# A change to a kernel

A Trainium2 kernel in Tile for eight cores. Each change is traced through the code before it is run; then its result is given, and at the end why.

## The inputs

From the reference program:

~~~python
kernel_name = 'mk_pixart_seq_d2_seqx_r8_ae5c6a'
~~~

The reference program's inputs, by name, type and shape, before any split over the cores:

~~~text
x: bfloat16 [4, 512, 128]
cond_1024: bfloat16 [4, 128]
ctx_1024: bfloat16 [4, 77, 128]
L0_xcond_ln_gamma: bfloat16 [128]
L0_xcond_ln_beta: bfloat16 [128]
L0_xcond_Wq: bfloat16 [128, 128]
L0_xcond_Wk: bfloat16 [128, 128]
L0_xcond_Wv: bfloat16 [128, 128]
L0_xcond_router_W: bfloat16 [384, 3]
L0_xcond_router_b: bfloat16 [3]
L0_xcond_e_w1: bfloat16 [3, 384, 256]
L0_xcond_e_b1: bfloat16 [3, 256]
L0_xcond_e_w2: bfloat16 [3, 256, 128]
L0_xcond_e_b2: bfloat16 [3, 128]
L0_xcond_gate_w1: bfloat16 [384, 128]
L0_xcond_gate_b1: bfloat16 [128]
L0_xcond_gate_w2: bfloat16 [128, 128]
L0_xcond_gate_b2: bfloat16 [128]
L0_xcond_out_w: bfloat16 [128, 128]
L0_xcond_out_b: bfloat16 [128]
L1_xcond_W_mod: bfloat16 [128, 768]
L1_xcond_b_mod: bfloat16 [768]
L1_xcond_W_qkv: bfloat16 [128, 384]
L1_xcond_b_qkv: bfloat16 [384]
L1_xcond_W_proj: bfloat16 [128, 128]
L1_xcond_b_proj: bfloat16 [128]
L1_xcond_W_qc: bfloat16 [128, 128]
L1_xcond_b_qc: bfloat16 [128]
L1_xcond_W_kvc: bfloat16 [128, 256]
L1_xcond_b_kvc: bfloat16 [256]
L1_xcond_W_cproj: bfloat16 [128, 128]
L1_xcond_b_cproj: bfloat16 [128]
L1_xcond_W_mlp1: bfloat16 [128, 512]
L1_xcond_b_mlp1: bfloat16 [512]
L1_xcond_W_mlp2: bfloat16 [512, 128]
L1_xcond_b_mlp2: bfloat16 [128]
~~~

## The kernel

This version passes the check below.

~~~python
import concourse.tile as tile
import concourse.bass as bass
from concourse import mybir
from concourse.libnrt import (
    PhysicalAddress,
    get_dma_mask_from_physical,
    logical_to_physical_core_id,
)
FP = mybir.dt.float32
BF = mybir.dt.bfloat16
A = mybir.ActivationFunctionType
O = mybir.AluOpType
X = mybir.AxisListType.X
XY = mybir.AxisListType.XY
ENG = mybir.EngineType
_B3 = ("core_a", "core_b")
SET_EXP = "natural_log_exp_and_others"
SET_SILU = "silu_and_others"
SET_GELU = "gelu_apprx_tanh_and_others"
def input_shard_spec():
    return {
        "x": (_B3, "hbm", None),
        "cond_1024": (_B3, None),
        "ctx_1024": (_B3, None, None),
    }
def _phys(arm, r):
    return logical_to_physical_core_id(
        arm.logical - arm.logical % 8 + r, arm.node_id_4, trn_type="TRN2"
    )
def _mask(a, b):
    return get_dma_mask_from_physical(a, b) & 0xFFFF
def kernel(tc, ins, outs):
    nc = tc.nc
    out = outs[0]
    P0 = "L0_xcond_"
    P1 = "L1_xcond_"
    NS = mybir.DependencyInfo(mybir.DependencyClass.NoSync, mybir.DependencyReason.DATA)
    from contextlib import ExitStack
    with ExitStack() as es:
        sb = es.enter_context(tc.sbuf_pool(name="sb", bufs=1))
        def T(name, shape, dt=BF):
            return sb.tile(shape, dt, name=name, tag=name)
        V, S, G, PE = nc.vector, nc.scalar, nc.gpsimd, nc.tensor
        sy = nc.sync
        set_table = S.preload_act_table_set
        act = S.activation
        def mm(o, l, r, start=True, stop=True, chk=False):
            return PE.matmul(o, lhsT=l, rhs=r, start=start, stop=stop, skip_group_check=chk)
        xn_par = T("xn_par", [128, 256])
        gat = T("gat", [128, 8, 256])
        cc = es.enter_context(
            tc.collective(replica_groups=[list(range(8))], shared_outs=[xn_par[:], gat[:]], sems=2)
        )
        def load(eng, name, shape, src):
            t = T(name, shape)
            eng.dma_start(out=t[:], in_=src)
            return t
        def col(name):
            return ins[name].rearrange("(p o) -> p o", o=1)
        def row(name):
            return ins[name].rearrange("(o p) -> o p", o=1)
        x_sb = load(sy, "x_sb", [128, 2, 128], ins["x"][0].rearrange("(p t) f -> p t f", t=2))
        ctx = load(sy, "ctx", [77, 128], ins["ctx_1024"][0])
        gb = T("gb", [128, 2])
        sy.dma_start(out=gb[:, 0:1], in_=col(P0 + "ln_gamma"))
        sy.dma_start(out=gb[:, 1:2], in_=col(P0 + "ln_beta"))
        wk = load(sy, "wk", [128, 128], ins[P0 + "Wk"][:, :])
        wq = load(sy, "wq", [128, 128], ins[P0 + "Wq"][:, :])
        wv = load(sy, "wv", [128, 128], ins[P0 + "Wv"][:, :])
        w1 = [T("w1_%d" % k, [128, 3, 256]) for k in range(3)]
        def load_w1(k):
            sy.dma_start(out=w1[k][:], in_=ins[P0 + "e_w1"][:, k * 128 : k * 128 + 128, :].rearrange("e p r -> p e r"))
        load_w1(1)
        rw = load(sy, "rw", [128, 3, 3], ins[P0 + "router_W"].rearrange("(k p) e -> p k e", p=128))
        load_w1(2)
        load_w1(0)
        gw1 = load(sy, "gw1", [128, 3, 128], ins[P0 + "gate_w1"].rearrange("(k p) f -> p k f", p=128))
        w2 = T("w2", [128, 3, 2, 128])
        sy.dma_start(
            out=w2[:].rearrange("p e k h -> p e (k h)"),
            in_=ins[P0 + "e_w2"].rearrange("e (p k) h -> p e (k h)", k=2),
        )
        wmod = load(sy, "wmod", [128, 768], ins[P1 + "W_mod"][:, :])
        gw2 = load(sy, "gw2", [128, 128], ins[P0 + "gate_w2"][:, :])
        ow = load(sy, "ow", [128, 128], ins[P0 + "out_w"][:, :])
        wqkv = load(sy, "wqkv", [128, 384], ins[P1 + "W_qkv"][:, :])
        wproj = load(sy, "wproj", [128, 128], ins[P1 + "W_proj"][:, :])
        wcp = load(sy, "wcp", [128, 128], ins[P1 + "W_cproj"][:, :])
        wkvc = load(sy, "wkvc", [128, 256], ins[P1 + "W_kvc"][:, :])
        wqc = load(sy, "wqc", [128, 128], ins[P1 + "W_qc"][:, :])
        wm1 = load(sy, "wm1", [128, 512], ins[P1 + "W_mlp1"][:, :])
        wm2 = load(sy, "wm2", [128, 4, 128], ins[P1 + "W_mlp2"].rearrange("(p k) f -> p k f", k=4))
        es.enter_context(tc.manual_schedule(engines={ENG.PE, ENG.Activation, ENG.DVE, ENG.Pool}))
        set_table(SET_EXP)
        ones = T("ones", [128, 256])
        V.memset(ones[:], 1.0)
        ident = T("ident", [128, 128])
        G.affine_select(
            out=ident[:], in_=ones[:, :128], pattern=[[-1, 128]],
            compare_op=O.is_equal, fill=0.0, base=0, channel_multiplier=1,
        )
        eps5 = T("eps5", [128, 1], FP)
        V.memset(eps5[:], 1e-5)
        eps6 = T("eps6", [128, 1], FP)
        V.memset(eps6[:], 1e-6)
        vte = T("vte", [128, 78])
        V.memset(vte[:, 0:1], 0.0)
        cond_e = T("cond_e", [128, 78])
        V.memset(cond_e[:], 0.0)
        br2 = T("br2", [128, 384])
        V.memset(br2[:], 0.0)
        pn = T("pn", [128, 2, 79])
        V.memset(pn[:, :, 0:1], 1.0)
        V.memset(pn[:, :, 78:79], 1.0)
        onesm = T("onesm", [128, 128])
        V.memset(onesm[:], 1.0 / 128.0)
        ebase = T("ebase", [128, 6], FP)
        V.memset(ebase[:], 2.718281828459045)
        e0r = T("e0r", [128, 128])
        V.memset(e0r[:], 0.0)
        V.memset(e0r[0:1, :], 1.0)
        onez = T("onez", [128, 4, 32])
        V.memset(onez[:], 0.0)
        for j in range(4):
            V.memset(onez[:, j, 8 * j : 8 * j + 8], 1.0)
        cnd_b = T("cnd_b", [128, 1])
        G.dma_start(out=cnd_b[:], in_=ins["cond_1024"].rearrange("o p -> p o"))
        vw = T("vw", [79, 899])
        G.dma_start(out=vw[78:79, 768:771], in_=row(P0 + "router_b"))
        G.dma_start(out=vw[78:79, 0:768], in_=ins[P0 + "e_b1"].rearrange("(o e) r -> o (e r)", o=1))
        G.dma_start(out=vw[78:79, 771:899], in_=row(P0 + "gate_b1"))
        G.dma_start(out=br2[0:1, :], in_=ins[P0 + "e_b2"].rearrange("(o e) r -> o (e r)", o=1))
        brow = T("brow", [11, 128])
        brow2 = T("brow2", [6, 128])
        def bias_rows(t, lst):
            pos = 0
            for nm_, k in lst:
                G.dma_start(out=t[pos : pos + k, :], in_=ins[nm_].rearrange("(k p) -> k p", k=k))
                pos += k
        bias_rows(brow, ((P0 + "gate_b2", 1), (P0 + "out_b", 1), (P1 + "b_mod", 6), (P1 + "b_qkv", 3)))
        pp = es.enter_context(tc.psum_pool(name="pp", bufs=1))
        def pre(name, shape, dt=FP):
            return pp.tile(shape, dt, name=name, tag="pre", bufs=1)
        with tc.psum_pool(name="ps1", bufs=1) as ps:
            def cp(name, shape, dt=FP):
                return ps.tile(shape, dt, name=name, tag="c", bufs=2)
            def hp(name, shape, dt=FP):
                return ps.tile(shape, dt, name=name, tag="h", bufs=4)
            dum = ps.tile([128, 512], FP, name="dum", tag="dum", bufs=1)
            def dummyw(n):
                for _ in range(n):
                    mm(dum[:], onesm[:], ones[:].rearrange("p (o f) -> p o f", o=1).to_broadcast([128, 2, 256]),
                       True, True, True)
            def dum256(n):
                for _ in range(n):
                    mm(dum[:, 0:256], onesm[:], ones[:], True, True, True)
            dummyw(6)
            st = T("st", [128, 2, 6], FP)
            mv = T("mv", [128, 2, 2], FP)
            rs0 = T("rs0", [128, 2], FP)
            xh = T("xh", [128, 2, 128])
            for t in range(2):
                V.bn_stats(st[:, t, :], x_sb[:, t, :])
            for t in range(2):
                V.bn_aggr(mv[:, t, :], st[:, t, :])
            act(rs0[:], mv[:, :, 1], A.Ln, bias=eps5[:, 0:1])
            act(rs0[:], rs0[:], A.Exp, scale=-0.5)
            cst = T("cst", [128, 6], FP)
            cmv = T("cmv", [128, 2], FP)
            crs = T("crs", [128, 1], FP)
            chx = T("chx", [128, 128])
            V.bn_stats(cst[:77], ctx[:])
            cen = T("cen", [128, 128])
            V.tensor_scalar(cen[:], ident[:], -1.0 / 128.0, None, O.add)
            V.bn_aggr(cmv[:77], cst[:77])
            p_ct = pre("p_ct", [128, 77], BF)
            PE.transpose(p_ct[:, :], ctx[:, :], ident[:77, :77])
            dum256(1)
            ctxT = T("ctxT", [128, 77])
            S.copy(ctxT[:], p_ct[:])
            for t in range(2):
                V.tensor_scalar(
                    xh[:, t, :], x_sb[:, t, :], mv[:, t, 0:1], rs0[:, t : t + 1], O.subtract, O.mult
                )
            act(crs[:77], cmv[:77, 1:2], A.Ln, bias=eps6[:77, 0:1])
            p_k = hp("p_k", [128, 77])
            mm(p_k[:], wk[:], ctxT[:])
            p_nx = [cp("p_nx%d" % t, [128, 128], BF) for t in range(2)]
            PE.transpose(p_nx[0][:], xh[:, 0, :], ident[:])
            PE.transpose(p_nx[1][:], xh[:, 1, :], ident[:])
            p_wq = hp("p_wq", [128, 128], BF)
            PE.transpose(p_wq[:], wq[:], ident[:])
            kT0 = T("kT0", [128, 77])
            S.copy(kT0[:], p_k[:])
            act(crs[:77], crs[:77], A.Exp, scale=-0.5)
            wqT = T("wqT", [128, 128])
            S.copy(wqT[:], p_wq[:])
            cv = T("cv", [128, 3], FP)
            V.tensor_copy(cv[:, 0:2], gb[:])
            gam, bet, cnd = cv[:, 0:1], cv[:, 1:2], cv[:, 2:3]
            nxT = T("nxT", [128, 256])
            for t in range(2):
                V.tensor_scalar(nxT[:, t * 128 : t * 128 + 128], p_nx[t][:], gam, bet, O.mult, O.add)
            dum256(1)
            p_kq = hp("p_kq", [128, 77])
            mm(p_kq[:], wqT[:], kT0[:])
            p_vt = hp("p_vt", [128, 77])
            mm(p_vt[:], wv[:], ctxT[:])
            kq = T("kq", [128, 77])
            S.mul(kq[:], p_kq[:], 128.0 ** -0.5)
            V.tensor_copy(vte[:, 1:78], p_vt[:])
            p_sc = cp("p_sc", [128, 2, 128])
            for t in range(2):
                mm(p_sc[:, t, 0:77], nxT[:, t * 128 : t * 128 + 128], kq[:])
            nm = T("nm", [128, 2], FP)
            V.tensor_reduce(nm[:], p_sc[:, :, 0:77], axis=X, op=O.max, negate=True)
            V.tensor_copy(cond_e[:, 0:1], cnd_b[:])
            V.tensor_copy(cv[:, 2:3], cnd_b[:])
            sc = T("sc", [128, 1])
            sct = T("sct", [128, 2], FP)
            V.tensor_scalar(sct[:, 0:1], cnd, -80.0, None, O.max)
            pe_ = T("pe_", [128, 2, 77])
            dn = T("dn", [128, 2], FP)
            rd = T("rd", [128, 2], FP)
            for t in range(2):
                act(pe_[:, t, :], p_sc[:, t, 0:77], A.Exp, bias=nm[:, t : t + 1], accum_out=dn[:, t : t + 1])
            act(sct[:, 1:2], sct[:, 0:1], A.Exp, scale=-1.0)
            set_table(SET_SILU)
            pvA = hp("pvA", [128, 512])
            pvB = hp("pvB", [128, 512])
            def vwmm(s_, k, st_):
                mm(pvA[:78, 0:512], s_[:], w1[k][:, 0:2, :].rearrange("p e r -> p (e r)"), st_, not st_, True)
                mm(pvB[:78, 0:256], s_[:], w1[k][:, 2, :], st_, not st_, True)
                mm(pvB[:78, 256:259], s_[:], rw[:, k, :], False, not st_, True)
            vwmm(vte, 1, True)
            for t in range(2):
                V.reciprocal(rd[:, t : t + 1], dn[:, t : t + 1])
                V.tensor_scalar(pn[:, t, 1:78], pe_[:, t, :], rd[:, t : t + 1], None, O.mult)
            p_pt = cp("p_pt", [128, 256], BF)
            PE.transpose(p_pt[:79, 0:128], pn[:, 0, :], ident[:])
            vwmm(cond_e, 2, False)
            PE.transpose(p_pt[:79, 128:256], pn[:, 1, :], ident[:])
            V.tensor_copy(vw[0:78, 512:771], pvB[:78, 0:259])
            pnT = T("pnT", [79, 256])
            V.tensor_copy(pnT[:], p_pt[:79, :])
            V.tensor_copy(vw[0:78, 0:512], pvA[:78, :])
            w1v = w1[0][:].rearrange("p e (q two) -> p e two q", two=2)
            vwv = vw[:, 0:768].rearrange("p (e q two) -> p e two q", e=3, two=2)
            hT = {}
            def nx_part(e):
                hT[e] = hp("hT%d" % e, [128, 512])
                for k in range(2 if e < 3 else 1):
                    mm(hT[e][:, k * 256 : k * 256 + 256], w1v[:, e, k, :] if e < 3 else gw1[:, 0, :], nxT[:],
                       k == 0, False, True)
            def pn_part(e):
                for k in range(2 if e < 3 else 1):
                    mm(hT[e][:, k * 256 : k * 256 + 256], vwv[:, e, k, :] if e < 3 else vw[:, 771:899], pnT[:],
                       False, True, True)
            p_lg = cp("p_lg", [128, 2, 4])
            nx_part(2)
            for t in range(2):
                mm(p_lg[:, t, 0:3], nxT[:, t * 128 : t * 128 + 128], rw[:, 0, :], t == 0, False, True)
            nx_part(0)
            for t in range(2):
                mm(p_lg[:, t, 0:3], pnT[:, t * 128 : t * 128 + 128], vw[:, 768:771], False, True, True)
            pn_part(2)
            pn_part(0)
            pvC = cp("pvC", [128, 128])
            mm(pvC[:78, :], vte[:], gw1[:, 1, :], True, False)
            mm(pvC[:78, :], cond_e[:], gw1[:, 2, :], False, True)
            nx_part(1)
            pn_part(1)
            nx_part(3)
            rm = T("rm", [128, 2, 1], FP)
            V.tensor_reduce(rm[:].rearrange("p a b -> p (a b)"), p_lg[:, :, 0:3], axis=X, op=O.max, negate=True)
            rz = T("rz", [128, 2, 3], FP)
            V.tensor_tensor(rz[:], p_lg[:, :, 0:3], rm[:].to_broadcast([128, 2, 3]), O.add)
            rp = T("rp", [128, 2, 3], FP)
            G.tensor_tensor(rp[:], ebase[:].rearrange("p (a b) -> p a b", a=2), rz[:], O.pow)
            V.tensor_copy(vw[0:78, 771:899], pvC[:78, :])
            pn_part(3)
            V.tensor_scalar(sct[:, 1:2], sct[:, 1:2], 1.0, None, O.add)
            V.reciprocal(sct[:, 0:1], sct[:, 1:2])
            V.tensor_tensor(sc[:], cnd, sct[:, 0:1], O.mult)
            V.tensor_scalar(chx[:77], ctx[:], cmv[:77, 0:1], crs[:77], O.subtract, O.mult)
            mask = T("mask", [128, 4], FP)
            V.tensor_reduce(
                mask[:], ident[:].rearrange("p (i j d) -> p j i d", i=4, j=4), axis=XY, op=O.add
            )
            hS = T("hS", [128, 4, 512])
            for e in (2, 0, 1):
                act(hS[:, e, :], hT[e][:], A.Silu)
            act(hS[:, 3, 0:256], hT[3][:, 0:256], A.Silu)
            oe = [hp("oe%d" % t, [128, 384]) for t in range(2)]
            for t in range(2):
                mm(oe[t][:], e0r[:], br2[:], True, False, True)
            for e in (2, 0, 1):
                for t in range(2):
                    for k in range(2):
                        mm(oe[t][:, e * 128 : e * 128 + 128], hS[:, e, k * 256 + t * 128 : k * 256 + t * 128 + 128],
                           w2[:, e, k, :], False, e == 1 and k == 1, True)
                if e == 2:
                    p_xT = cp("p_xT", [128, 256], BF)
                    for t in range(2):
                        PE.transpose(p_xT[:, t * 128 : t * 128 + 128], x_sb[:, t, :], ident[:])
                    dummyw(1)
                elif e == 0:
                    dummyw(1)
            p_g = hp("p_g", [128, 256])
            mm(p_g[:], gw2[:], hS[:, 3, 0:256])
            p_bc = pre("p_bc", [128, 16], BF)
            PE.transpose(p_bc[:, 0:11], brow[:, :], ident[:11, :11])
            oeS = [T("oeS%d" % t, [128, 384]) for t in range(2)]
            xT = T("xT", [128, 256])
            S.copy(oeS[0][:], oe[0][:])
            S.copy(oeS[1][:], oe[1][:])
            rsum = T("rsum", [128, 2], FP)
            V.tensor_reduce(rsum[:], rp[:], axis=X, op=O.add)
            rr = T("rr", [128, 2, 1], FP)
            V.reciprocal(rr[:].rearrange("p a b -> p (a b)"), rsum[:])
            pr = T("pr", [128, 2, 3], FP)
            V.tensor_tensor(pr[:], rp[:], rr[:].to_broadcast([128, 2, 3]), O.mult)
            dg = T("dg", [128, 6, 128])
            def mkdg(t):
                for e in range(3):
                    V.tensor_scalar(dg[:, t * 3 + e, :], ident[:], pr[:, t, e : e + 1], 0.5, O.mult, O.mult)
            mkdg(0)
            V.tensor_copy(xT[:], p_xT[:])
            mkdg(1)
            bc = T("bc", [128, 16], FP)
            V.tensor_copy(bc[:, 0:11], p_bc[:, 0:11])
            hb = T("hb", [128, 2], FP)
            V.tensor_scalar(hb[:], bc[:, 0:2], 0.5, None, O.mult)
            p_mod = pre("p_mod", [128, 8])
            for j in range(6):
                mm(p_mod[:, j : j + 1], wmod[:, j * 128 : j * 128 + 128], sc[:], j == 0, True, True)
            dum256(2)
            p_r = cp("p_r", [128, 256])
            for t in range(2):
                for e in range(3):
                    mm(p_r[:, t * 128 : t * 128 + 128], oeS[t][:, e * 128 : e * 128 + 128],
                       dg[:, t * 3 + e, :], t == 0 and e == 0, e == 2, True)
            tg = T("tg", [128, 256], FP)
            act(tg[:], p_g[:], A.Tanh, scale=0.5, bias=hb[:, 0:1])
            set_table(SET_EXP)
            rS = T("rS", [128, 256])
            V.tensor_copy(rS[:], p_r[:])
            p_xc1 = cp("p_xc1", [128, 256])
            mm(p_xc1[:], cen[:], xT[:], True, False)
            dum256(1)
            p_r2 = hp("p_r2", [128, 256])
            mm(p_r2[:], ow[:], rS[:])
            tg1 = T("tg1", [128, 256], FP)
            V.tensor_scalar(tg1[:], tg[:], 1.0, None, O.add)
            y0 = T("y0", [128, 256])
            V.scalar_tensor_tensor(y0[:], p_r2[:], hb[:, 1:2], tg1[:], O.add, O.mult)
            mm(p_xc1[:], cen[:], y0[:], False, True)
            def ln_feat(name, xc, eps, alloc, fill):
                sq = T(name + "_sq", [128, 256])
                S.square(sq[:], xc)
                pv = alloc(name + "_pv", [128, 256])
                fill(1)
                mm(pv[:, 0:256], onesm[:], sq[:])
                fill(2)
                rs = T(name + "_rs", [128, 256], FP)
                act(rs[:], pv[:, 0:256], A.Ln, bias=eps[:, 0:1])
                act(rs[:], rs[:], A.Exp, scale=-0.5)
                xn = T(name + "_xn", [128, 256])
                return xn, rs
            xn1, rs1 = ln_feat("l1", p_xc1[:], eps6, cp, dum256)
            mod = T("mod", [128, 6], FP)
            V.tensor_tensor(mod[:], p_mod[:, 0:6], bc[:, 2:8], O.add)
            s1 = T("s1", [128, 2], FP)
            V.tensor_scalar(s1[:, 0:1], mod[:, 1:2], 1.0, None, O.add)
            V.tensor_scalar(s1[:, 1:2], mod[:, 4:5], 1.0, None, O.add)
            modb = T("modb", [128, 6])
            V.tensor_copy(modb[:], mod[:])
            gate_a = mod[:, 2:3]
            wqkvm = T("wqkvm", [128, 384])
            V.tensor_scalar(wqkvm[:], wqkv[:], s1[:, 0:1], None, O.mult)
            p_b = pre("p_b", [128, 8])
            mm(p_b[:, 0:1], wqkv[:, 0:128], modb[:, 0:1], True, True, True)
            mm(p_b[:, 1:2], wqkv[:, 256:384], modb[:, 0:1], False, True, True)
            dum256(2)
            bcol = T("bcol", [128, 2], FP)
            V.tensor_tensor(bcol[:, 0:1], p_b[:, 0:1], bc[:, 8:9], O.add)
            V.tensor_tensor(bcol[:, 1:2], p_b[:, 1:2], bc[:, 10:11], O.add)
            bqm = T("bqm", [128, 4], FP)
            V.tensor_scalar(bqm[:], mask[:], bcol[:, 0:1], None, O.mult)
            V.tensor_tensor(xn1[:], p_xc1[:], rs1[:], O.mult)
            vz = T("vz", [128, 4, 4, 4, 32])
            vcz = T("vcz", [128, 4, 4, 32])
            for c in range(2):
                G.memset(vz[:, c].rearrange("p b c d -> p (b c d)"), 0.0)
            bias_rows(brow2, ((P1 + "b_qc", 1), (P1 + "b_kvc", 2), (P1 + "b_proj", 1), (P1 + "b_cproj", 1),
                              (P1 + "b_mlp2", 1)))
            bm1 = T("bm1", [1, 512])
            G.dma_start(out=bm1[:], in_=row(P1 + "b_mlp1"))
            for arm in tc.SwitchCoreId([ENG.Pool], n=512):
                me = arm.logical % 8
                pd = _phys(arm, me ^ 1)
                cc.remote_dma(
                    xn_par[:], xn1[:], remote_sem=cc.sems[0], pid=PhysicalAddress.from_phys(pd).pnc,
                    routing_id=arm.pa.rid, dma_engine_mask=_mask(arm.pa.phys, pd),
                )
            for c in range(2, 4):
                G.memset(vz[:, c].rearrange("p b c d -> p (b c d)"), 0.0)
            G.memset(vcz[:].rearrange("p b c d -> p (b c d)"), 0.0)
            cc.wait_inc(cc.sems[0], 16, acquire=[xn_par[:]])
        ps = es.enter_context(tc.psum_pool(name="ps2", bufs=1, reuse_waits="tile"))
        def big(name, shape, dt=FP):
            return ps.tile(shape, dt, name=name, tag="big", bufs=3)
        xb = pre
        def accb(name, shape, dt=FP):
            return ps.tile(shape, dt, name=name, tag="acc", bufs=1)
        def vz_dst(tl, n, off):
            a = tl[:]
            return bass.AP(tensor=a.tensor, offset=a.offset + off,
                           ap=[[a.ap[0][0], n], [128, 4], [40, 4], [1, 8]])
        class Qm:
            def __init__(self, name, bcolv, bm, a, b):
                self.t, self.bcolv, self.bm, self.a, self.b = T(name, [128, 4, 256]), bcolv, bm, a, b
            def dve(self, j):
                V.tensor_scalar(self.t[:, j, :], self.a[:, 0:256], self.bcolv, mask[:, j : j + 1], O.add, O.mult)
            def act(self, j):
                S.activation(self.t[:, j, :], self.b[:, 0:256], A.Identity, scale=mask[:, j : j + 1],
                             bias=self.bm[:, j : j + 1])
        kT = [T("kT%d" % c, [128, 128]) for c in range(4)]
        def k_out(c, src):
            V.tensor_copy(kT[c][:], src)
        def v_out(c, src):
            V.tensor_copy(vz_dst(vz, 128, c * 512), src.rearrange("p (i j d) -> p i j d", i=4, j=4))
        pk0 = big("pk0", [128, 256])
        pqa = big("pqa", [128, 256])
        pqb = accb("pqb", [128, 256])
        pv0 = xb("pv0", [128, 256])
        qm = Qm("qm", bcol[:, 0:1], bqm, pqa, pqb)
        mm(pqb[:], wqkvm[:, 0:128], xn1[:])
        mm(pk0[:], wqkvm[:, 128:256], xn1[:])
        mm(pqa[:], wqkvm[:, 0:128], xn1[:])
        for c in range(2):
            mm(pv0[:, c * 128 : c * 128 + 128], xn1[:, c * 128 : c * 128 + 128], wqkvm[:, 256:384],
               c == 0, True, True)
        qm.act(1)
        k_out(0, pk0[:, 0:128])
        qm.dve(0)
        qm.dve(2)
        qm.dve(3)
        for c in range(2):
            v_out(c, pv0[:, c * 128 : c * 128 + 128])
        k_out(1, pk0[:, 128:256])
        class Attn:
            def __init__(self, name, q, kt, chunks, vsel, nk):
                self.name, self.q, self.kt, self.vsel, self.nk = name, q, kt, vsel, nk
                self.tiles = [(c, jp, ip) for c in chunks for jp in range(2) for ip in range(2)]
                self.nt = len(self.tiles)
                self.s, self.p, self.first = {}, {}, set()
            def S(self, n):
                c, jp, ip = self.tiles[n]
                nk = self.nk
                s_ = big("%s_s%d" % (self.name, n), [128, 2, 512])
                for ii in range(2):
                    i = ip * 2 + ii
                    mm(s_[:nk, ii, :], self.kt[c][32 * i : 32 * i + 32, 0:nk],
                       self.q[32 * i : 32 * i + 32, 2 * jp : 2 * jp + 2, :].rearrange("p a b -> p (a b)"))
                p_ = sb.tile([128, 2, 2, 256], BF, name=self.name + "p", tag="prob", bufs=5)
                act(p_[:nk].rearrange("p a b c -> p (a b c)"),
                    s_[:nk].rearrange("p a b -> p (a b)"), A.Exp, scale=8.0 ** -0.5)
                self.p[n] = p_
            def PV(self, ns, last=False):
                nk = self.nk
                for jj in range(2):
                    for w in range(2):
                        for n in ns:
                            c, jp, ip = self.tiles[n]
                            j = jp * 2 + jj
                            for ii in range(2):
                                i = ip * 2 + ii
                                l = self.vsel(c, i, j) if w == 0 else onez[:nk, j, :]
                                st_ = i not in self.first
                                self.first.add(i)
                                mm(self.acc[32 * i : 32 * i + 32, w * 256 : w * 256 + 256], l,
                                   self.p[n][:nk, ii, jj, :], st_, last and jj == 1 and w == 1, True)
            def run(self, hooks=()):
                hooks = list(hooks)
                nt = self.nt
                self.S(0)
                self.S(1)
                self.acc = accb(self.name + "acc", [128, 512])
                self.S(2)
                for u in range(nt // 2):
                    if 2 * u + 3 < nt:
                        self.S(2 * u + 3)
                    if u < nt // 2 - 1:
                        self.PV((2 * u, 2 * u + 1))
                    else:
                        self.PV((2 * u,), True)
                        self.PV((2 * u + 1,), True)
                    if 2 * u + 4 < nt:
                        self.S(2 * u + 4)
                    if hooks:
                        hooks.pop(0)()
                return self.acc
        def normalize(name, acc):
            r = T(name + "_rd", [128, 256], FP)
            act(r[:], acc[:, 256:512], A.Ln)
            act(r[:], r[:], A.Exp, scale=-1.0)
            o = T(name + "_o", [128, 256])
            V.tensor_tensor(o[:], acc[:, 0:256], r[:], O.mult)
            return o
        L = {}
        def h_par():
            pkv = xb("pkv", [128, 512])
            mm(pkv[:, 0:256], wqkvm[:, 128:256], xn_par[:], True, True, True)
            for c in range(2):
                mm(pkv[:, 256 + c * 128 : 384 + c * 128], xn_par[:, c * 128 : c * 128 + 128], wqkvm[:, 256:384],
                   False, True, True)
            for k in range(2):
                k_out(2 + k, pkv[:, k * 128 : k * 128 + 128])
            for k in range(2):
                v_out(2 + k, pkv[:, 256 + k * 128 : 384 + k * 128])
        def h_bias():
            p_bc2 = pre("p_bc2", [128, 8], BF)
            PE.transpose(p_bc2[:, 0:6], brow2[:, :], ident[:6, :6])
            L["bd"] = bd = T("bd", [128, 8], FP)
            V.tensor_copy(bd[:, 0:6], p_bc2[:, 0:6])
            bcolb = T("bcolb", [128, 2])
            V.tensor_copy(bcolb[:, 0:1], bcol[:, 1:2])
            V.tensor_copy(bcolb[:, 1:2], bd[:, 2:3])
            p_b2 = pre("p_b2", [128, 8])
            mm(p_b2[:, 0:1], wproj[:], bcolb[:, 0:1], True, True, True)
            mm(p_b2[:, 1:2], wcp[:], bcolb[:, 1:2], False, True, True)
            L["bqcm"] = bqcm = T("bqcm", [128, 4], FP)
            V.tensor_scalar(bqcm[:], mask[:], bd[:, 0:1], None, O.mult)
            L["bc2"] = bc2 = T("bc2", [128, 3], FP)
            V.tensor_tensor(bc2[:, 0:2], p_b2[:, 0:2], bd[:, 3:5], O.add)
            V.tensor_tensor(bc2[:, 0:1], bc2[:, 0:1], gate_a, O.mult)
            V.tensor_tensor(bc2[:, 2:3], mod[:, 5:6], bd[:, 5:6], O.mult)
            L["x1p"] = x1p = T("x1p", [128, 256])
            V.scalar_tensor_tensor(x1p[:], y0[:], bc2[:, 0:1], xT[:], O.add, O.add)
            L["x1pp"] = x1pp = T("x1pp", [128, 256])
            V.tensor_scalar(x1pp[:], x1p[:], bc2[:, 1:2], None, O.add)
        def h_proj():
            p_wp = pre("p_wp", [128, 256], BF)
            PE.transpose(p_wp[:, 0:128], wproj[:], ident[:])
            PE.transpose(p_wp[:, 128:256], wcp[:], ident[:])
            L["wpT"] = wpT = T("wpT", [128, 2, 128])
            V.tensor_scalar(wpT[:, 0, :], p_wp[:, 0:128], gate_a, None, O.mult)
            V.tensor_copy(wpT[:, 1, :], p_wp[:, 128:256])
        def h_proj2():
            p_wpc = pre("p_wpc", [128, 256])
            mm(p_wpc[:, 0:128], L["wpT"][:, 0, :], cen[:], True, True, True)
            mm(p_wpc[:, 128:256], L["wpT"][:, 1, :], cen[:], False, True, True)
            L["wpC"] = wpC = T("wpC", [128, 2, 128])
            V.tensor_copy(wpC[:].rearrange("p a b -> p (a b)"), p_wpc[:])
        def h_cross():
            p_cn = pre("p_cn", [128, 77], BF)
            PE.transpose(p_cn[:], chx[:77, :], ident[:77, :77])
            L["cnT"] = cnT = T("cnT", [128, 77])
            V.tensor_copy(cnT[:], p_cn[:])
        def h_cross2():
            p_kc = pre("p_kc", [128, 208])
            mm(p_kc[:, 0:77], wkvc[:, 0:128], L["cnT"][:], True, True, True)
            mm(p_kc[:77, 80:208], L["cnT"][:], wkvc[:, 128:256], False, True, True)
            L["kcT"] = kcT = T("kcT", [128, 77])
            V.tensor_copy(kcT[:], p_kc[:, 0:77])
            V.tensor_copy(vz_dst(vcz, 77, 0), p_kc[:77, 80:208].rearrange("p (i j d) -> p i j d", i=4, j=4))
        def h_mlp():
            L["wm1m"] = wm1m = T("wm1m", [128, 512])
            V.tensor_scalar(wm1m[:], wm1[:], s1[:, 1:2], None, O.mult)
            p_br = pre("p_br", [128, 512])
            mm(p_br[0:1, :], modb[:, 3:4], wm1[:], True, False)
            mm(p_br[0:1, :], ones[0:1, 0:1], bm1[:], False, True)
            L["b1r"] = b1r = T("b1r", [1, 512])
            V.tensor_copy(b1r[:], p_br[0:1, :])
        def h_mlp2():
            gmd = T("gmd", [128, 128])
            V.tensor_scalar(gmd[:], ident[:], mod[:, 5:6], None, O.mult)
            p_gm = pre("p_gm", [128, 128])
            mm(p_gm[:], ones[:, 0:128], gmd[:])
            gm = T("gm", [128, 1, 128])
            V.tensor_copy(gm[:, 0, :], p_gm[:])
            L["w2g"] = w2g = T("w2g", [128, 4, 128])
            V.tensor_tensor(w2g[:], wm2[:], gm[:].to_broadcast([128, 4, 128]), O.mult)
            L["p_xc2"] = p_xc2 = xb("p_xc2", [128, 256])
            mm(p_xc2[:], cen[:], L["x1p"][:], True, False)
        def hooks2(*fs):
            def f():
                for g in fs:
                    g()
            return f
        sa = Attn("sa", qm.t, kT, [0, 1, 2, 3], lambda c, i, j: vz[:, c, i, j, :], 128)
        acc = sa.run([h_par, h_bias, h_proj, h_proj2, hooks2(h_cross, h_cross2), h_mlp, h_mlp2])
        x1p, x1pp, wpC, kcT, wm1m, b1r, w2g, bd, bc2 = (
            L[k] for k in ("x1p", "x1pp", "wpC", "kcT", "wm1m", "b1r", "w2g", "bd", "bc2"))
        def nofill(n):
            pass
        oT = normalize("sa", acc)
        p_xc2 = L["p_xc2"]
        mm(p_xc2[:], wpC[:, 0, :], oT[:], False, True)
        xn2, rs2 = ln_feat("l2", p_xc2[:], eps6, big, nofill)
        V.tensor_tensor(xn2[:], p_xc2[:], rs2[:], O.mult)
        q2 = Qm("qm2", bd[:, 0:1], L["bqcm"], big("pq2a", [128, 256]), big("pq2b", [128, 256]))
        mm(q2.a[:], wqc[:], xn2[:])
        mm(q2.b[:], wqc[:], xn2[:])
        p_pj = accb("p_pj", [128, 256])
        mm(p_pj[:], wproj[:], oT[:])
        q2.act(1)
        q2.dve(0)
        q2.dve(2)
        q2.dve(3)
        x2 = T("x2", [128, 256])
        V.scalar_tensor_tensor(x2[:], p_pj[:], gate_a, x1pp[:], O.mult, O.add)
        ca = Attn("ca", q2.t, [kcT], [0], lambda c, i, j: vcz[:77, i, j, :], 77)
        p_xc3 = xb("p_xc3", [128, 256])
        def h_x2():
            mm(p_xc3[:], cen[:], x2[:], True, False)
        acc2 = ca.run([h_x2])
        o2T = normalize("ca", acc2)
        mm(p_xc3[:], wpC[:, 1, :], o2T[:], False, True)
        xn3, rs3 = ln_feat("l3", p_xc3[:], eps6, big, nofill)
        set_table(SET_GELU)
        V.tensor_tensor(xn3[:], p_xc3[:], rs3[:], O.mult)
        p_cj = big("p_cj", [128, 256])
        mm(p_cj[:], wcp[:], o2T[:])
        x3 = T("x3", [128, 256])
        V.scalar_tensor_tensor(x3[:], p_cj[:], bc2[:, 2:3], x2[:], O.add, O.add)
        hm = [big("hm%d" % t, [128, 4, 128]) for t in range(2)]
        wm1v = wm1m[:].rearrange("p (q k) -> p k q", k=4)
        b1v = b1r[:].rearrange("p (q k) -> p k q", k=4)
        p_y = [big("p_y0", [128, 128]), accb("p_y1", [128, 128])]
        for t in range(2):
            for k in range(4):
                mm(hm[t][:, k, :], b1v[:, k, :], ones[0:1, 0:128], k == 0, False, True)
        for t in range(2):
            for k in range(4):
                mm(hm[t][:, k, :], wm1v[:, k, :], xn3[:, t * 128 : t * 128 + 128], False, True, True)
        for t in range(2):
            mm(p_y[t][:], x3[:, t * 128 : t * 128 + 128], ident[:], True, False)
        yo = T("yo", [128, 256])
        for t in range(2):
            hg = T("hg%d" % t, [128, 4, 128])
            act(hg[:].rearrange("p a b -> p (a b)"), hm[t][:].rearrange("p a b -> p (a b)"), A.Gelu_apprx_tanh)
            for k in range(4):
                mm(p_y[t][:], hg[:, k, :], w2g[:, k, :], False, k == 3)
            V.tensor_copy(yo[:, t * 128 : t * 128 + 128], p_y[t][:])
        ov = out.rearrange("b (h p t) f -> p (b h) (t f)", h=2, t=2)
        for arm in tc.SwitchCoreId([ENG.Pool, ENG.SP, ENG.Activation], n=512):
            me = arm.logical % 8
            pd = _phys(arm, 0)
            if me:
                cc.remote_dma(
                    gat[:, me], yo[:], remote_sem=cc.sems[1], pid=PhysicalAddress.from_phys(pd).pnc,
                    routing_id=arm.pa.rid, dma_engine_mask=_mask(arm.pa.phys, pd),
                )
            else:
                tot = sum(bin(_mask(_phys(arm, r), pd)).count("1") for r in range(1, 8))
                cc.wait_inc(cc.sems[1], tot, acquire=[gat[:]])
                nc.sync.dma_start(out=ov[:, 0], in_=yo[:])
                nc.sync.dma_start(out=ov[:, 1:4], in_=gat[:, 1:4])
                nc.scalar.dma_start(out=ov[:, 4:8], in_=gat[:, 4:8])
~~~

## The check

Each version is built for the chip and then run in the instruction-level simulator with its race detector on. The run must end, and the outputs must be finite and agree with the reference within bounds. A version can fail by a data race, a semaphore race, a deadlock, NaN or inf, wrong values, a read of memory that it has not written, or a refusal by the build. The simulator fills memory that was never written with NaN and refuses most reads of bytes that still belong to an earlier tile. Tile gives a tile its slot at its first write; tiles of one tag take their slots in the order in which the code first writes them, while other ready work may be reordered; a deadlock over slots is found when the kernel is built. The race detector takes semaphore waits and drains, with what follows from them, as order. Queue order serves between TensorE's matmuls and transposes, except in the row-tile case below; on another engine it does not order a compute instruction's write after an earlier compute instruction's read, whatever the distance. It also counts as data races, when nothing orders them, two engines on one PSUM bank and 32-partition quadrant, reads included; two matmuls from different row tiles of one tiling mode into one bank and quadrant; and two Pool instructions in which different Q7 cores both read or both write the same 16 partitions, the cores being counted from each operand's start partition. A wait on an engine's compute instruction covers its earlier compute instructions. Most reads of SBUF or PSUM bytes last written under another tensor's name are refused, padding included.

## Change 1, to the kernel above

~~~diff
--- before.py
+++ after.py
@@ -13,6 +13,8 @@
 X = mybir.AxisListType.X
 XY = mybir.AxisListType.XY
 ENG = mybir.EngineType
+EPS_HI = 9.98377799987793e-07
+EPS_LO = 1e-6 - EPS_HI
 _B3 = ("core_a", "core_b")
 SET_EXP = "natural_log_exp_and_others"
 SET_SILU = "silu_and_others"
@@ -103,6 +105,10 @@
         V.memset(eps5[:], 1e-5)
         eps6 = T("eps6", [128, 1], FP)
         V.memset(eps6[:], 1e-6)
+        epst = T("epst", [128, 256])
+        V.memset(epst[:], 0.0)
+        V.memset(epst[0:1, :], EPS_HI)
+        V.memset(epst[32:33, :], EPS_LO)
         vte = T("vte", [128, 78])
         V.memset(vte[:, 0:1], 0.0)
         cond_e = T("cond_e", [128, 78])
@@ -154,7 +160,7 @@
             def dum256(n):
                 for _ in range(n):
                     mm(dum[:, 0:256], onesm[:], ones[:], True, True, True)
-            dummyw(6)
+            dummyw(5)
             st = T("st", [128, 2, 6], FP)
             mv = T("mv", [128, 2, 2], FP)
             rs0 = T("rs0", [128, 2], FP)
@@ -175,24 +181,21 @@
             V.bn_aggr(cmv[:77], cst[:77])
             p_ct = pre("p_ct", [128, 77], BF)
             PE.transpose(p_ct[:, :], ctx[:, :], ident[:77, :77])
-            dum256(1)
             ctxT = T("ctxT", [128, 77])
             S.copy(ctxT[:], p_ct[:])
             for t in range(2):
                 V.tensor_scalar(
                     xh[:, t, :], x_sb[:, t, :], mv[:, t, 0:1], rs0[:, t : t + 1], O.subtract, O.mult
                 )
-            act(crs[:77], cmv[:77, 1:2], A.Ln, bias=eps6[:77, 0:1])
             p_k = hp("p_k", [128, 77])
             mm(p_k[:], wk[:], ctxT[:])
             p_nx = [cp("p_nx%d" % t, [128, 128], BF) for t in range(2)]
             PE.transpose(p_nx[0][:], xh[:, 0, :], ident[:])
-            PE.transpose(p_nx[1][:], xh[:, 1, :], ident[:])
             p_wq = hp("p_wq", [128, 128], BF)
             PE.transpose(p_wq[:], wq[:], ident[:])
+            PE.transpose(p_nx[1][:], xh[:, 1, :], ident[:])
             kT0 = T("kT0", [128, 77])
             S.copy(kT0[:], p_k[:])
-            act(crs[:77], crs[:77], A.Exp, scale=-0.5)
             wqT = T("wqT", [128, 128])
             S.copy(wqT[:], p_wq[:])
             cv = T("cv", [128, 3], FP)
@@ -201,13 +204,14 @@
             nxT = T("nxT", [128, 256])
             for t in range(2):
                 V.tensor_scalar(nxT[:, t * 128 : t * 128 + 128], p_nx[t][:], gam, bet, O.mult, O.add)
-            dum256(1)
             p_kq = hp("p_kq", [128, 77])
             mm(p_kq[:], wqT[:], kT0[:])
             p_vt = hp("p_vt", [128, 77])
             mm(p_vt[:], wv[:], ctxT[:])
             kq = T("kq", [128, 77])
             S.mul(kq[:], p_kq[:], 128.0 ** -0.5)
+            act(crs[:77], cmv[:77, 1:2], A.Ln, bias=eps6[:77, 0:1])
+            act(crs[:77], crs[:77], A.Exp, scale=-0.5)
             V.tensor_copy(vte[:, 1:78], p_vt[:])
             p_sc = cp("p_sc", [128, 2, 128])
             for t in range(2):
@@ -225,7 +229,6 @@
             for t in range(2):
                 act(pe_[:, t, :], p_sc[:, t, 0:77], A.Exp, bias=nm[:, t : t + 1], accum_out=dn[:, t : t + 1])
             act(sct[:, 1:2], sct[:, 0:1], A.Exp, scale=-1.0)
-            set_table(SET_SILU)
             pvA = hp("pvA", [128, 512])
             pvB = hp("pvB", [128, 512])
             def vwmm(s_, k, st_):
@@ -233,17 +236,16 @@
                 mm(pvB[:78, 0:256], s_[:], w1[k][:, 2, :], st_, not st_, True)
                 mm(pvB[:78, 256:259], s_[:], rw[:, k, :], False, not st_, True)
             vwmm(vte, 1, True)
+            vwmm(cond_e, 2, False)
             for t in range(2):
                 V.reciprocal(rd[:, t : t + 1], dn[:, t : t + 1])
                 V.tensor_scalar(pn[:, t, 1:78], pe_[:, t, :], rd[:, t : t + 1], None, O.mult)
+            S.copy(vw[0:78, 512:771], pvB[:78, 0:259])
+            set_table(SET_SILU)
             p_pt = cp("p_pt", [128, 256], BF)
             PE.transpose(p_pt[:79, 0:128], pn[:, 0, :], ident[:])
-            vwmm(cond_e, 2, False)
-            PE.transpose(p_pt[:79, 128:256], pn[:, 1, :], ident[:])
-            V.tensor_copy(vw[0:78, 512:771], pvB[:78, 0:259])
+            V.tensor_copy(vw[0:78, 0:512], pvA[:78, :])
             pnT = T("pnT", [79, 256])
-            V.tensor_copy(pnT[:], p_pt[:79, :])
-            V.tensor_copy(vw[0:78, 0:512], pvA[:78, :])
             w1v = w1[0][:].rearrange("p e (q two) -> p e two q", two=2)
             vwv = vw[:, 0:768].rearrange("p (e q two) -> p e two q", e=3, two=2)
             hT = {}
@@ -258,6 +260,8 @@
                        False, True, True)
             p_lg = cp("p_lg", [128, 2, 4])
             nx_part(2)
+            PE.transpose(p_pt[:79, 128:256], pn[:, 1, :], ident[:])
+            V.tensor_copy(pnT[:], p_pt[:79, :])
             for t in range(2):
                 mm(p_lg[:, t, 0:3], nxT[:, t * 128 : t * 128 + 128], rw[:, 0, :], t == 0, False, True)
             nx_part(0)
@@ -355,19 +359,20 @@
             y0 = T("y0", [128, 256])
             V.scalar_tensor_tensor(y0[:], p_r2[:], hb[:, 1:2], tg1[:], O.add, O.mult)
             mm(p_xc1[:], cen[:], y0[:], False, True)
-            def ln_feat(name, xc, eps, alloc, fill):
+            def ln_feat(name, xc, alloc, fill):
+                pv = alloc(name + "_pv", [128, 256])
+                mm(pv[:, 0:256], ones[:, 0:128], epst[:], True, False)
                 sq = T(name + "_sq", [128, 256])
                 S.square(sq[:], xc)
-                pv = alloc(name + "_pv", [128, 256])
                 fill(1)
-                mm(pv[:, 0:256], onesm[:], sq[:])
-                fill(2)
+                mm(pv[:, 0:256], onesm[:], sq[:], False, True)
+                fill(4)
                 rs = T(name + "_rs", [128, 256], FP)
-                act(rs[:], pv[:, 0:256], A.Ln, bias=eps[:, 0:1])
-                act(rs[:], rs[:], A.Exp, scale=-0.5)
+                act(pv[:, 0:256], pv[:, 0:256], A.Ln)
+                act(rs[:], pv[:, 0:256], A.Exp, scale=-0.5)
                 xn = T(name + "_xn", [128, 256])
                 return xn, rs
-            xn1, rs1 = ln_feat("l1", p_xc1[:], eps6, cp, dum256)
+            xn1, rs1 = ln_feat("l1", p_xc1[:], cp, dum256)
             mod = T("mod", [128, 6], FP)
             V.tensor_tensor(mod[:], p_mod[:, 0:6], bc[:, 2:8], O.add)
             s1 = T("s1", [128, 2], FP)
@@ -435,15 +440,15 @@
         pqb = accb("pqb", [128, 256])
         pv0 = xb("pv0", [128, 256])
         qm = Qm("qm", bcol[:, 0:1], bqm, pqa, pqb)
-        mm(pqb[:], wqkvm[:, 0:128], xn1[:])
         mm(pk0[:], wqkvm[:, 128:256], xn1[:])
         mm(pqa[:], wqkvm[:, 0:128], xn1[:])
+        mm(pqb[:], wqkvm[:, 0:128], xn1[:])
         for c in range(2):
             mm(pv0[:, c * 128 : c * 128 + 128], xn1[:, c * 128 : c * 128 + 128], wqkvm[:, 256:384],
                c == 0, True, True)
+        S.copy(kT[0][:], pk0[:, 0:128])
+        qm.dve(0)
         qm.act(1)
-        k_out(0, pk0[:, 0:128])
-        qm.dve(0)
         qm.dve(2)
         qm.dve(3)
         for c in range(2):
@@ -452,59 +457,61 @@
         class Attn:
             def __init__(self, name, q, kt, chunks, vsel, nk):
                 self.name, self.q, self.kt, self.vsel, self.nk = name, q, kt, vsel, nk
-                self.tiles = [(c, jp, ip) for c in chunks for jp in range(2) for ip in range(2)]
-                self.nt = len(self.tiles)
-                self.s, self.p, self.first = {}, {}, set()
-            def S(self, n):
-                c, jp, ip = self.tiles[n]
+                self.units = [(c, jp) for c in chunks for jp in range(2)]
+                self.nu = len(self.units)
+                self.p, self.first = {}, set()
+            def S(self, u):
+                c, jp = self.units[u]
                 nk = self.nk
-                s_ = big("%s_s%d" % (self.name, n), [128, 2, 512])
-                for ii in range(2):
-                    i = ip * 2 + ii
-                    mm(s_[:nk, ii, :], self.kt[c][32 * i : 32 * i + 32, 0:nk],
-                       self.q[32 * i : 32 * i + 32, 2 * jp : 2 * jp + 2, :].rearrange("p a b -> p (a b)"))
-                p_ = sb.tile([128, 2, 2, 256], BF, name=self.name + "p", tag="prob", bufs=5)
-                act(p_[:nk].rearrange("p a b c -> p (a b c)"),
-                    s_[:nk].rearrange("p a b -> p (a b)"), A.Exp, scale=8.0 ** -0.5)
-                self.p[n] = p_
-            def PV(self, ns, last=False):
-                nk = self.nk
+                st = [big("%s_s%d%d" % (self.name, u, h), [128, 2, 512]) for h in range(2)]
+                isJ = u in (0, self.nu - 1)
+                if isJ:
+                    for h in range(2):
+                        for i in range(4):
+                            mm(st[h][:nk, i % 2, (i // 2) * 256 : (i // 2) * 256 + 256],
+                               self.kt[c][32 * i : 32 * i + 32, 0:nk],
+                               self.q[32 * i : 32 * i + 32, 2 * jp + h, :], i < 2, True, True)
+                else:
+                    for i in (2, 3, 0, 1):
+                        mm(st[i // 2][:nk, i % 2, :], self.kt[c][32 * i : 32 * i + 32, 0:nk],
+                           self.q[32 * i : 32 * i + 32, 2 * jp : 2 * jp + 2, :].rearrange("p a b -> p (a b)"))
+                for h in range(2):
+                    p_ = sb.tile([128, 2, 2, 256], BF, name=self.name + "p", tag="prob", bufs=5)
+                    act(p_[:nk].rearrange("p a b c -> p (a b c)"),
+                        st[h][:nk].rearrange("p a b -> p (a b)"), A.Exp, scale=8.0 ** -0.5)
+                    for i in range(4):
+                        for jj in range(2):
+                            if isJ and jj == h:
+                                self.p[u, i, jj] = p_[:nk, i % 2, i // 2, :]
+                            elif not isJ and i // 2 == h:
+                                self.p[u, i, jj] = p_[:nk, i % 2, jj, :]
+            def PV(self, u):
+                c, jp = self.units[u]
+                last = u == self.nu - 1
                 for jj in range(2):
+                    j = jp * 2 + jj
                     for w in range(2):
-                        for n in ns:
-                            c, jp, ip = self.tiles[n]
-                            j = jp * 2 + jj
-                            for ii in range(2):
-                                i = ip * 2 + ii
-                                l = self.vsel(c, i, j) if w == 0 else onez[:nk, j, :]
-                                st_ = i not in self.first
-                                self.first.add(i)
-                                mm(self.acc[32 * i : 32 * i + 32, w * 256 : w * 256 + 256], l,
-                                   self.p[n][:nk, ii, jj, :], st_, last and jj == 1 and w == 1, True)
+                        for i in range(4):
+                            l = self.vsel(c, i, j) if w == 0 else onez[:self.nk, j, :]
+                            st_ = i not in self.first
+                            self.first.add(i)
+                            mm(self.acc[32 * i : 32 * i + 32, w * 256 : w * 256 + 256], l,
+                               self.p[u, i, jj], st_, last and jj == 1 and w == 1, True)
             def run(self, hooks=()):
                 hooks = list(hooks)
-                nt = self.nt
                 self.S(0)
-                self.S(1)
                 self.acc = accb(self.name + "acc", [128, 512])
-                self.S(2)
-                for u in range(nt // 2):
-                    if 2 * u + 3 < nt:
-                        self.S(2 * u + 3)
-                    if u < nt // 2 - 1:
-                        self.PV((2 * u, 2 * u + 1))
-                    else:
-                        self.PV((2 * u,), True)
-                        self.PV((2 * u + 1,), True)
-                    if 2 * u + 4 < nt:
-                        self.S(2 * u + 4)
+                for u in range(self.nu):
+                    if u + 1 < self.nu:
+                        self.S(u + 1)
+                    self.PV(u)
                     if hooks:
                         hooks.pop(0)()
                 return self.acc
         def normalize(name, acc):
             r = T(name + "_rd", [128, 256], FP)
-            act(r[:], acc[:, 256:512], A.Ln)
-            act(r[:], r[:], A.Exp, scale=-1.0)
+            act(acc[:, 256:512], acc[:, 256:512], A.Ln)
+            act(r[:], acc[:, 256:512], A.Exp, scale=-1.0)
             o = T(name + "_o", [128, 256])
             V.tensor_tensor(o[:], acc[:, 0:256], r[:], O.mult)
             return o
@@ -593,12 +600,16 @@
         acc = sa.run([h_par, h_bias, h_proj, h_proj2, hooks2(h_cross, h_cross2), h_mlp, h_mlp2])
         x1p, x1pp, wpC, kcT, wm1m, b1r, w2g, bd, bc2 = (
             L[k] for k in ("x1p", "x1pp", "wpC", "kcT", "wm1m", "b1r", "w2g", "bd", "bc2"))
-        def nofill(n):
-            pass
+        D = {}
+        def fill2(n):
+            for _ in range(n):
+                mm(D["t"][:, 0:256], onesm[:], ones[:], True, True, True)
+        D["t"] = big("dum2", [128, 512])
+        fill2(4)
         oT = normalize("sa", acc)
         p_xc2 = L["p_xc2"]
         mm(p_xc2[:], wpC[:, 0, :], oT[:], False, True)
-        xn2, rs2 = ln_feat("l2", p_xc2[:], eps6, big, nofill)
+        xn2, rs2 = ln_feat("l2", p_xc2[:], big, fill2)
         V.tensor_tensor(xn2[:], p_xc2[:], rs2[:], O.mult)
         q2 = Qm("qm2", bd[:, 0:1], L["bqcm"], big("pq2a", [128, 256]), big("pq2b", [128, 256]))
         mm(q2.a[:], wqc[:], xn2[:])
@@ -616,9 +627,11 @@
         def h_x2():
             mm(p_xc3[:], cen[:], x2[:], True, False)
         acc2 = ca.run([h_x2])
+        D["t"] = big("dum3", [128, 512])
+        fill2(4)
         o2T = normalize("ca", acc2)
         mm(p_xc3[:], wpC[:, 1, :], o2T[:], False, True)
-        xn3, rs3 = ln_feat("l3", p_xc3[:], eps6, big, nofill)
+        xn3, rs3 = ln_feat("l3", p_xc3[:], big, fill2)
         set_table(SET_GELU)
         V.tensor_tensor(xn3[:], p_xc3[:], rs3[:], O.mult)
         p_cj = big("p_cj", [128, 256])
~~~

### Trace

1. The diff, in its order.
 - New constants EPS_HI and EPS_LO, and a new SBUF tile `epst` [128, 256] with three DVE memsets.
 - Dummy matmuls into `dum` are cut; the `p_nx[1]` and `p_wq` transposes swap; the `crs` Ln/Exp move later on ACT.
 - `set_table(SET_SILU)` moves later; `vwmm(cond_e, 2, False)` moves up; the pvB copy into `vw` moves from DVE to ACT; the second half of `p_pt` and the `pnT` copy move after `nx_part(2)`.
 - `ln_feat` seeds `pv` by a matmul from `epst`, then accumulates, and runs Ln in place in PSUM.
 - Phase 2: the `pqb` matmul moves after `pqa`; the first kT copy goes to ACT.
 - `Attn`: units of two `big` tiles, with a "J" layout for the first and last unit; PV per unit.
 - `normalize`: Ln in place in `acc`.
 - `dum2` and `dum3`, tag big, with `fill2`.

2. `epst`: does the seed give 1e-6? `ones[:, 0:128]` as lhsT sums 128 partitions of `epst`: EPS_HI at partition 0, EPS_LO at 32, zero elsewhere. The tile is bf16; EPS_HI is its value of 1e-6 and EPS_LO supplies the remainder. All 128 rows are memset first, and the starts 0 and 32 are quadrant starts. The variance matmul then adds with start False onto columns 0 to 255, whose bits the seed set. The value is var + 1e-6, so dropping the bias is right.

3. Slots of tag c at l1: p_r, p_xc1, l1_pv with 2 bufs. l1_pv takes p_r's slot, freed by the `rS` copy, which comes before `ow` on PE and hence before y0. PE reaches the seed after `mm(p_xc1[:], cen[:], y0[:], False, True)`. No cycle.

4. Moved code around `vw`. pvB is [78, 259] fp32, one bank, complete after `vwmm(cond_e, 2, False)`. ACT reads it after the sct Exp, a Copy with no new partition mixing, into `vw[0:78, 512:771]`; DVE reads pvA, another bank. Row 78 of `vw` comes from the Pool DMAs, as before. `pn_part(2)` reads columns 512 to 767, which the ACT copy writes under the same tile name, so Tile sees the dependency.

5. `p_pt`: first half transposed, then `nx_part(2)` takes an h slot, then the second half. Tag h order: p_k, p_wq, p_kq, p_vt, pvA, pvB, hT2. hT2 takes p_kq's slot, long read by `S.mul`. Tag c: p_sc, p_pt, p_lg; p_lg takes p_sc's slot, whose last reader is the ACT Exp feeding pn. The `pnT` copy is placed after the second transpose in program order and waits for it. DVE's earlier `vw[0:78, 0:512]` copy needs pvA only. No wait points backwards.

6. In-place Ln: `act(pv[:, 0:256], pv[:, 0:256], A.Ln)` writes fp32 PSUM from ACT, a 4-byte dtype, legal. The Exp following reads it on ACT, a dependency through one tile that Tile tracks. In `normalize`, ACT rewrites columns 256 to 511 of `acc` and DVE reads 0 to 255 only after `r`, so the two engines do not meet in that bank.

7. pk0, pqa, then s00 (third slot), s01, s10 (pqa's slot). Each S writes two tiles; a J unit writes h 0 then 1; a middle unit writes `st[1]` first, then `st[0]`. S(1) precedes PV(0), and its slots wait only for ACT's Exp, which depends on earlier PE matmuls. The prob tag holds 5: units u and u+1 need 4. dum2 plus l2_pv are two, leaving one for pq2a; pq2b follows after release. No cycle appears.

8. Matmuls of a J unit: which banks do they write? `st[h]` is [128, 2, 512] fp32: index 0 is one 2 KiB bank, index 1 the next. The line is `mm(st[h][:nk, i % 2, (i // 2) * 256 : (i // 2) * 256 + 256], self.kt[c][32 * i : 32 * i + 32, 0:nk], ...)`. For u = 0, h = 0:
 - i = 0: bank 0, columns 0 to 255, start True, K rows 0 to 31.
 - i = 1: bank 1, columns 0 to 255, start True, rows 32 to 63.
 - i = 2: bank 0, columns 256 to 511, start False, rows 64 to 95.
 - i = 3: bank 1, columns 256 to 511, rows 96 to 127.
 The flags are sound: i = 2 finds the bits cleared by i = 0 and overwrites.

9. Are i = 0 and i = 2 ordered? Their operands start at partitions 0 and 64, so they are row tiles 0 and 2 of one 32-row tiling mode. Both write partitions 0 to 127, that is all four quadrants of bank 0. The Trainium skill's PSUM page says different row tiles cannot access one bank at the same time and that software must synchronise them; its measured case gives a PSUM collision or silently wrong sums. Disjoint columns do not help.

10. Does anything put a wait between them? The four matmuls are adjacent on PE; between them no new result of another engine is consumed, since all four read what the same writes put into `kt` and `q`. A wait of i = 2 on DVE for q is on another engine's instruction and says nothing of i = 0's completion. Tile gives two TensorE instructions queue order only, and the check excludes queue order across row tiles. i = 1 and i = 3 in bank 1 are the same.

11. Middle units: `st[i // 2][:nk, i % 2, :]` gives each i its own bank, for i = 2, 3, 0, 1, as the former code did. There row tiles never share a bank. For `ca`, nu = 2, so both units are J and the clash recurs with nk = 77. PV uses K = 128 or 77 and different column quadrants of `acc`; no row tiles there.

12. Forecast: the epsilon seed, the reordered phase 1, the in-place Ln and the slots close. The J layout pairs row tiles 0 and 2, and 1 and 3, in one bank and all its quadrants with nothing between them, on every schedule, starting at `sa` unit 0. A reported data race is expected first.

Verdict before the run: it fails with a data race (chance of passing: 4 in 100).

### Result

The version failed with a data race.

~~~text
concourse.bass_interp.WorkerRaceCondition: Worker process crashed during simulation: 1 (exit code 1), 2 (exit code 1), 3 (exit code 1), 4 (exit code 1), 5 (exit code 1), 6 (exit code 1), 7 (exit code 1), 8 (exit code 1)
Worker 1 raised bass_rust.PsumBankConflict: PSUM bank conflict (core 0): PE WRITE(sa_s00_1006) and the earlier PE WRITE(sa_s00_1006) both use PSUM bank 3, partitions 0-31, and nothing orders them: the earlier instruction is PE instruction #194 and engine PE is only synchronized with PE instructions through #186. PSUM collision: two Tensor Engine matmuls from different row tiles (stationary operands at SBUF partitions 0 and 64, tiling mode 32x128) write the same PSUM bank quadrant (partitions 0-127 and 0-127) without ordering. The PE array runs different row tiles of one tiling mode concurrentl [cut]
Prior Instruction I-1008 :  PE Matmult wait:S[DVE_88]>=76 out=[dt.float32@sa_s00_1006_set:[[1024, 128], [1, 256]]] in=[dt.bfloat16@qm_992_set:[[1024, 32], [1, 256]], dt.bfloat16@kT0_984_set:[[128, 32], [1, 128]]] start_tensor_calc=True stop_tensor_calc=True tile_size=(32, 128) tile_position=(0, 0) ldweights=False  layer=timed_kernel
Current Instruction I-1010 :  PE Matmult out=[dt.float32@sa_s00_1006_set+256:[[1024, 128], [1, 256]]] in=[dt.bfloat16@qm_992_set+65536:[[1024, 32], [1, 256]], dt.bfloat16@kT0_984_set+8192:[[128, 32], [1, 128]]] start_tensor_calc=False stop_tensor_calc=True tile_size=(32, 128) tile_position=(64, 0) ldweights=False  layer=timed_kernel
Prior Instruction Traceback:
File "kernel.py", line 600, in kernel
acc = sa.run([h_par, h_bias, h_proj, h_proj2, hooks2(h_cross, h_cross2), h_mlp, h_mlp2])
File "kernel.py", line 502, in run
self.S(0)
File "kernel.py", line 471, in S
mm(st[h][:nk, i % 2, (i // 2) * 256 : (
~~~

## Trying a fix

Steps 8 to 10 found this fault: in `sa_s00`, PSUM bank 3, the matmuls at `tile_position` (0, 0) and (64, 0) are i = 0 and i = 2, and PE is synchronised only through #186, before #194. A repair gives each i its own bank; the last unit and `ca` share the line.

~~~diff
--- before.py
+++ after.py
@@ -469,7 +469,7 @@
                     for h in range(2):
                         for i in range(4):
-                            mm(st[h][:nk, i % 2, (i // 2) * 256 : (i // 2) * 256 + 256],
+                            mm(st[i // 2][:nk, i % 2, h * 256 : h * 256 + 256],
                                self.kt[c][32 * i : 32 * i + 32, 0:nk],
-                               self.q[32 * i : 32 * i + 32, 2 * jp + h, :], i < 2, True, True)
+                               self.q[32 * i : 32 * i + 32, 2 * jp + h, :], h == 0, True, True)
                 else:
                     for i in (2, 3, 0, 1):
@@ -482,7 +482,5 @@
                     for i in range(4):
                         for jj in range(2):
-                            if isJ and jj == h:
-                                self.p[u, i, jj] = p_[:nk, i % 2, i // 2, :]
-                            elif not isJ and i // 2 == h:
+                            if i // 2 == h:
                                 self.p[u, i, jj] = p_[:nk, i % 2, jj, :]
             def PV(self, u):
~~~

Each bank of a score unit now receives only one i, hence one row tile; its second half lands in columns whose bits the first cleared. The probability views follow that layout. Slots keep their count: three big buffers, at most four live prob tiles. In unit 0 the second tile now asks for its slot earlier, but waits only on `qm.dve` reads that precede it. A fault hidden later in phase 2 remains the risk, a wrong row count in `PV` above all. Chance of passing: 82 in 100.

The patched version passed the check.

The run confirms that a bank for each i removes the race in units 0 and 7 of `sa` and in both units of `ca`; the patched version was not run on a chip. The patch cures the fault and adds no wait. It gives up one part of the J layout: each Exp now needs both halves of q, while the half-by-half issue of the matmuls stays.

## Why change 1 failed

The deciding rule is on the Trainium skill's PSUM page and repeated in the message: different row tiles of one tiling mode may not write one bank and quadrant unordered. Before the change `s_[:nk, ii, :]` gave each of the two row tiles in a score tile its own bank.

The hazard is real on trn2: that page reports a measured collision, error 1004, at four or more fp32 columns per matmul.

The trace in hindsight. The forecast was right, by the true cause. Step 9 decided it, with step 8 giving the columns and step 10 the missing wait. Step 7 is false where it says "s10 (pqa's slot)": s01 of unit 0 is written before it and takes pqa's slot, whose last reader `qm.dve(3)` comes on DVE before pk0's last reader `k_out(1)`; and unit 1 of `sa` is a middle unit (nu = 8), its loop starts at i = 2, so `st[1]`, that is s11, is written before s10. The same step is also false where it says that the slots of S(1) "wait only for ACT's Exp": pk0's slot waits for the kT copies, one of them `k_out(1)` on DVE. The finding that slots make no cycle survives, since those copies, the `qm.dve` reads and the Exp that frees s00 need only earlier matmuls. The failing version itself reached the simulator, so the build found no deadlock over slots. The patched version leaves the epsilon seed, the reordered phase 1 and the in-place Ln as the change wrote them, and its pass bears out the forecast that they hold under this check.

To carry over. When a change packs matmuls whose operands start at different 32-partition rows into column halves of one PSUM bank, check that no two row tiles of one tiling mode write the same bank and quadrant without a wait or an explicit drain between them: disjoint columns and PE queue order do not separate them. A bank for each row tile is one way, and the one that the former code and the patch use.
